# A change to a kernel

A Trainium2 kernel in raw Bass. Each change is traced through the code before it is run; then its result is given, and at the end why.

## The inputs

From the reference program:

~~~python
kernel_name = 'mk_gnn_resnorm_d4_gnn_r8_f2c5f4'
~~~

The reference program's inputs, by name, type and shape:

~~~text
x: float32 [12500, 64]
src: int32 [200000]
dst: int32 [200000]
edge_attr_64: float32 [200000, 64]
edge_type_8: int32 [200000]
edge_weight: float32 [200000]
L0_gnn_W_self: float32 [64, 64]
L0_gnn_W_neigh: float32 [64, 64]
L0_gnn_bias: float32 [64]
L1_gnn_W1: float32 [64, 64]
L1_gnn_b1: float32 [64]
L1_gnn_W2: float32 [64, 64]
L1_gnn_b2: float32 [64]
L2_gnn_W: float32 [64, 128]
L2_gnn_b: float32 [64]
L2_gnn_gamma: float32 [64]
L2_gnn_beta: float32 [64]
L3_gnn_W_self: float32 [64, 64]
L3_gnn_b_self: float32 [64]
L3_gnn_W: float32 [8, 64, 64]
L3_gnn_att_src: float32 [8, 64]
L3_gnn_att_dst: float32 [8, 64]
L3_gnn_bias: float32 [8, 64]
~~~

## The kernel

This version passes the check below. Parts that the changes do not touch are left out, as marked.

~~~python
import concourse.bass as bass
from concourse import mybir
from contextlib import ExitStack
N, E, D, R = 12500, 200000, 64, 8
P, S = 128, 8
GE = P * S
G = -(-E // GE)
EP = G * GE
Q = 4
IT = G // Q
W = 128
NW = -(-N // W)
NP = NW * W
FW = 32
BT = 7
NB = NW // BT
BC = BT * W
HB = BC // 2
# ... lines 19 to 24 stand in the diff
NCH = G // CH
CR = CH * R
H = 64
L = GE + 2 * H
LB = L + 8
LAG = 2 * CH + 4
BODY = 2 * CH
SETTLE = 2
BREAK = 2.0 ** 100
BIG = 1e37
NS_ROOTS = 4
NO_EDGE = -1e30
HE = GE // 2
EPS_LN = 1e-5
WEIGHTS = [("ws65", (65, 64)), ("wn", (64, 64)), ("w1", (64, 64)), ("b1", (64, 1)), ("w2b", (65, 64)),
           ("wi", (64, 64)), ("wj", (64, 64)), ("b2", (1, 64)), ("gamma", (64, 1)), ("beta", (64, 1)),
           ("wself", (64, 64)), ("bself", (1, 64)), ("wcat", (64, 512)), ("wrt", (64, 512)),
           ("att", (64, 16)), ("rbias", (1, 512))]
def program(nc, x, src_p, dst_p, type_p, weight_p, dst_f, type_f, dst_c, dst_w, type_w, edge_attr, weights, out):
    f32, i32, i16, bf16 = mybir.dt.float32, mybir.dt.int32, mybir.dt.int16, mybir.dt.bfloat16
# ... lines 45 to 52 stand in the diff
    with ExitStack() as ctx:
        sb = lambda n, s, d=f32: ctx.enter_context(nc.sbuf_tensor(n, s, d))
        ps = lambda n, s: ctx.enter_context(nc.psum_tensor(n, s, f32))
        sem = lambda n: ctx.enter_context(nc.semaphore(n))
        ident, iota = sb("ident", [128, 128]), sb("iota", [128, W])
        fine_col, node_col = sb("fine_col", [128, NP // FW]), sb("node_col", [128, NW])
        half_col = sb("half_col", [128, 2 * NW])
        rel_col = sb("rel_col", [128, R])
        wt = {n: sb("w_" + n, [128 if n == "wcat" else s[0], s[1]]) for n, s in WEIGHTS}
        wn66, wj66 = sb("wn66", [D + 2, D + 2]), sb("wj66", [D + 2, D])
        wj2, w12 = sb("wj2", [2 * D, D]), sb("w12", [2 * D, D])
        wd65, wself2 = sb("wd65", [65, D]), sb("wself2", [2 * D, D])
        sdw, brow = sb("sdw", [2 * D, 2 * R]), sb("brow", [1, HROW])
        ident_b = sb("ident_b", [HROW + 1, HROW])
        eps_col, root_table = sb("eps_col", [128, 1]), sb("root_table", [128, NS_ROOTS])
        idx = sb("idx", [P, Q, S], i32)
        gat = sb("gat", [P, Q, S, HROW])
        ea = sb("ea", [P, Q, S, D])
        msg = sb("msg", [P, 2, S, HROW])
# ... lines 72 to 78 left out
        sum_t = sb("sum_t", [128, NP + W - FW])
# ... lines 80 to 82 left out
        falls, falls_i = sb("falls", [P, 2]), sb("falls_i", [1, 1], i32)
        ones_col, blank = sb("ones_col", [128, 1]), sb("blank", [128, 1])
        ends_g, ends_i = sb("ends_g", [SG, 2, 2]), sb("ends_i", [SG, 4, 2], i32)
        wcols, wrows, wones = sb("wcols", [SG, 6, 2]), sb("wrows", [1, 8, G]), sb("wones", [1, G])
        wint = sb("wint", [1, 3, G], i32)
        xs, xt = sb("xs", [128, 2, BT, D]), sb("xt", [128, 2, BC])
        work = sb("work", [128, 4 * LB])
        def part_of(buf, at, *shape):
            size = 1
            for n in shape:
                size *= n
            flat, names = buf[:, at:at + size], "abc"[:len(shape)]
            return flat.rearrange(f"p ({' '.join(names)}) -> p {' '.join(names)}", **dict(zip(names, shape)))
        xd = part_of(work, 0, 2, BT, D + 1)
        ya, yb = part_of(work, 910, BT, D), part_of(work, 1358, BT, D)
        yo, stage = part_of(work, 1806, 2, BT, D), part_of(work, 2702, 2, BC)
# ... lines 99 to 107 stand in the diff
        dtab_v = [dtab, part_of(sum_t, 9000, NW, 2 * R)]
        src_i, type_i, dst_i = [trip_flat.bitcast(i32)[:, k * T:(k + 1) * T] for k in range(3)]
        dstn_i = scan_flat.bitcast(i32)[:, 0:T + H]
        dst16 = scan_flat[:, 2 * T:2 * T + T // 2].bitcast(i16)
        stat_i = oh[0:SG, :, :, :].rearrange("p a s w -> p (a s w)")[:, 0:2 * GE].bitcast(i32)
# ... lines 113 to 124 stand in the diff
        wide_last = spread_of(trip, 4328, 1)
        wide = [wide_most[:, s, :, :] for s in range(S - 1)] + [wide_last[:, 0, :, :]]
        wide_self = ea[:, :, :, :].rearrange("p q s d -> p (q s d)")[:, 2 * S * HROW:2 * S * HROW + S * CR]
        wide_self = wide_self.rearrange("p (s g r) -> p s g r", s=S, r=R)
        oht_tile = oht[:, :].rearrange("n (p s) -> n p s", s=S)
        any_cut = [sum_t[:, k * HE:(k + 1) * HE] for k in range(24)]
        any_score, any_self_row, any_type_i = any_cut[0], any_cut[1], any_cut[3].bitcast(i32)
        any_type, any_off, any_alpha = any_cut[4], any_cut[6], any_cut[7]
        any_mask, any_val = [sum_t[:, k * HE:(k + R) * HE].rearrange("p (r e) -> p r e", r=R) for k in (8, 16)]
        any_dst = drow[:, 0, 0:HE]
        any_max, any_self = dtab[:, :, 0:R], dtab[:, :, R:2 * R]
        any_den = part_of(trip_s, 0, NW, R)
        any_col = trip_s[:, NW * R:(NW + 1) * R].unsqueeze(1)
        any_row = ea[0:1, 0, :, :].rearrange("a s d -> a (s d)")[:, 0:HE]
        p_all = ps("p_all", [128, 4, 512])
        p_sum, p_tr = p_all[:, 0:2, :], p_all[:, 2:4, :]
# ... lines 141 to 148 left out
        y_bank = [p_a[:, 1, 0:4 * HROW].rearrange("p (t c) -> p t c", c=HROW),
                  p_b[:, 0, 0:3 * HROW].rearrange("p (t c) -> p t c", c=HROW)]
# ... lines 151 to 159 left out
        s_hest = [sem(f"s_hest{q}") for q in range(Q)]
        s_held = [sem(f"s_held{u}") for u in range(2)]
# ... lines 162 to 165 left out
        s_scan_copy = sem("s_scan_copy")
# ... lines 167 to 197 left out
        every_pass = [*s_idx, *s_gat, *s_free, *s_ea, *s_hest, *s_held, s_pre, s_msg, *s_oh[0], *s_oh[1], *s_oh[2],
                      *s_oh[3], *s_oh[5], *s_agg, *s_sum.values(), s_scan_copy, *s_drow, s_drused, s_shifted,
# ... lines 200 to 254 left out
        def group_windows(eng, table, g):
            v = eng.value_load(win[0:1, table, bass.ds(g, 1)], min_val=0, max_val=(NW * G << 16) - 1)
            return eng.snap((v >> 7) & 511), eng.snap((v & 127) + 1), eng.snap(v >> 16)
        def within(v, most):
            return nc.s_assert_within(v, 0, most, skip_runtime_bounds_check_because=(
                "a group's last window holds its largest dst, which is below NP"))
# ... lines 261 to 283 left out
        def rows(table, b):
            return table[bass.ds(b * BC, BC), :].rearrange("(t p) d -> p t d", p=W)
        def of_group(buf, g):
            return buf[:, bass.ds(g, 1), :].rearrange("p a s -> p (a s)")
        def bc(ap, *shape):
            return ap.to_broadcast(list(shape))
        def by_tile(ap, width):
            return bc(ap.unsqueeze(2), P, S, width)
        def nodes(b, width=BC, at=0):
            return bass.ds(b * BC + at, width)
# ... lines 294 to 298 left out
        def _(sp):
# ... lines 300 to 317 left out
            sp.dma_start(ident_b[HROW:HROW + 1, :], brow[0:1, :]).then_inc(s_patch, 16)
# ... lines 319 to 332 left out
            def dense_io(n):
# ... lines 334 to 338 left out
                def store(u, it, b):
                    if n in Y:
                        sp.dma_start(rows(Y[n], b), yo[:, u, :, :]).then_inc(s_yst[u], 16)
                    elif n == 4:
                        sp.dma_start(rel_d[bass.ds(b * BC * R, BC * R), :]
                                     .rearrange("(t p r) c -> p t (r c)", p=W, r=R),
                                     hst[:, u, :, :, :].rearrange("p t r c -> p t (r c)")).then_inc(s_yst[u], 16)
# ... lines 346 to 427 left out
            ea_slot = [ea[:, q, :, :].rearrange("p s d -> p (s d)") for q in range(Q)]
# ... lines 429 to 444 left out
            def reload(u, a):
                sp.dma_start(hre[:, u, :, :].rearrange("p s c -> p (s c)"),
                             he_d[bass.ds(a, 1), :, :].rearrange("a p e -> (a p) e")).then_inc(s_held[u], 16)
# ... lines 448 to 472 left out
            with sp.If(out_of_order(sp)):
# ... lines 474 to 516 left out
                for k in range(3):
                    with sp.Fori(0, G) as g:
                        for h in range(2):
                            e = g * GE + h * HE
                            sp.sem_clear(s_any_dma)
                            sp.dma_start(any_dst, dst16_d[bass.ds(e, HE)].unsqueeze(0).to_broadcast([128, HE]))\
                                .then_inc(s_any_dma, 16)
                            sp.dma_start(any_type_i, type_f[bass.ds(e, HE)].unsqueeze(0).to_broadcast([128, HE]))\
                                .then_inc(s_any_dma, 16)
                            for c, row in enumerate((any_score, any_self_row)):
                                sp.dma_start(row, score_d[c, bass.ds(e, HE)].unsqueeze(0).to_broadcast([128, HE]))\
                                    .then_inc(s_any_dma, 16)
                            sp.wait_ge(s_any_dma, 64)
                            sp.sem_inc(s_any_in, 1)
                            wait_reg(sp, s_any_used, g * 2 + (k * 2 * G + h + 1))
                            if k == 2:
                                sp.dma_start(alpha_d[bass.ds(e, HE)].unsqueeze(0), any_row).then_inc(s_any_dma, 16)
# ... lines 534 to 544 stand in the diff
            dense_io(5)
        @block.gpsimd
        def _(pool):
            nc.gpsimd.memset(ident[:, :], 0.0).then_inc(s_const, 1)
            pool.wait_ge(s_const, 1)
            exact = dict(allow_small_or_imprecise_dtypes=True)
            nc.gpsimd.affine_select(out=ident[:, :], in_=ident[:, :], compare_op=ALU.not_equal, fill=1.0, base=0,
                                    pattern=[[-1, 128]], channel_multiplier=1).then_inc(s_const, 1)
            nc.gpsimd.iota(iota[:, :], pattern=[[1, W]], base=0, channel_multiplier=0, **exact).then_inc(s_const, 1)
            nc.gpsimd.iota(fine_col[:, :], pattern=[[FW, NP // FW]], base=0, channel_multiplier=0, **exact)\
                .then_inc(s_const, 1)
            nc.gpsimd.iota(node_col[:, :], pattern=[[W, NW]], base=0, channel_multiplier=1, **exact)\
                .then_inc(s_const, 1)
            nc.gpsimd.iota(half_col[:, :], pattern=[[W // 2, 2 * NW]], base=0, channel_multiplier=1, **exact)\
                .then_inc(s_const, 1)
            nc.gpsimd.iota(rel_col[:, :], pattern=[[1, R]], base=0, channel_multiplier=0, **exact).then_inc(s_const, 1)
            def gather_pass(n, table, width):
                with pool.Fori(0, IT) as it:
                    for q in range(Q):
                        wait_reg(pool, s_idx[q], it * 16 + 16 * (1 + IT * n))
# ... lines 565 to 571 stand in the diff
                gather_pass(0, x, D)
                for n, table in ((1, x1_d), (2, x2_d)):
                    pool.wait_ge(s_table, n)
# ... lines 575 to 581 stand in the diff
                pool.sem_inc(s_redo, 1)
                pool.wait_ge(s_go, 1)
                all_gathers()
            with pool.Fori(0, NI) as it:
                for u in range(2):
                    for piece, (lo, hi) in enumerate(((0, 4), (4, BT))):
                        k, count = h_slot(5, hi - 1, it * 2 + u)
                        wait_reg(pool, s_hc[k], count + 1)
                        width = R * D // 2
                        v = self_h[u][:, lo:hi, :, :].rearrange("p t r d -> p t (r d)")
                        for step in range(3):
                            nc.gpsimd.tensor_tensor(v[:, :, 0:width], v[:, :, 0:width], v[:, :, width:2 * width], ALU.add)\
                                .then_inc(s_pch, 1)
                            wait_reg(pool, s_pch, it * 12 + (u * 6 + piece * 3 + step + 1))
                            width //= 2
        @block.scalar
        def _(act):
# ... lines 599 to 606 left out
            nc.scalar.activation(sum_t[0:D + 2, :], bc(blank[0:D + 2, :], D + 2, NP + W - FW), ACT.Copy).then_inc(s_again_exp, 1)
            def stage_in(n, width):
                def copies(it, u, b):
                    wait_reg(act, s_mm[n], b + 1)
                    nc.scalar.activation(stage[0:width, u, :], sum_t[0:width, nodes(b)], ACT.Copy)
# ... lines 612 to 614 left out
                    nc.scalar.activation(xt[0:D, u, :], p_tr_flat[0:D, 0:BC], ACT.Copy).then_inc(s_stage[n], 1)
                return copies
            def take_turned(n, u, b):
                pairs = BT // 2 * W
                wait_reg(act, s_tr[n], b + 1)
                nc.scalar.activation(xt[:, u, 0:pairs], turn_bank[n][u][:, 0:pairs], ACT.Copy)
                nc.scalar.activation(xt[0:D, u, pairs:pairs + W], turn_bank[n][u][0:D, pairs:pairs + W], ACT.Copy)\
# ... lines 622 to 652 left out
            def pass1(it, c):
                j, b, u = block_of(it, c)
                if live(c):
                    t = it * BODY + c
                    wait_for(act, s_pre, t + 1)
                    nc.scalar.activation(msg_d[:, c % 2, :, :], ea[:, c % Q, :, :], ACT.Relu).then_inc(s_msg, 1)
# ... lines 659 to 666 left out
            def turn2(u, b):
                wait_for(act, s_mm[2], b + 1)
                wait_for(act, s_tr[2], b + 3)
                nc.scalar.activation(stage[0:D + 1, u, :], p_tr_flat[0:D + 1, 0:BC], ACT.Copy)\
# ... lines 671 to 677 left out
            def layers34():
# ... lines 679 to 681 left out
                def scale_shift(it, u, b):
                    wait_reg(act, s_mid[3], b + 1)
                    nc.scalar.activation(stage[0:D, u, :], sum_t[0:D, nodes(b)], ACT.Identity,
# ... lines 685 to 690 left out
                def even_tiles(it, u, b):
                    wait_reg(act, s_yfree[4], b + 1)
                    for t in range(0, BT, 2):
                        k, count = h_slot(4, t, b)
                        wait_reg(act, s_h[k], count)
                        nc.scalar.activation(hst[:, u, t, :, 0:D], h_bank[4][k].rearrange("p (r d) -> p r d", r=R), ACT.Copy)\
                            .then_inc(s_hc[k], 1)
                    wait_reg(act, s_hc[k], count + 1)
                    act.sem_inc(s_act[4], 1)
                two_step(act, turned, even_tiles)
                act.wait_ge(s_zero, 2)
                below, above = dtab_v[1][0:64, :, :], dtab_v[1][64:128, 0:NW - 1, :]
                act.dma_start(below, dtab[64:128, :, :]).then_inc(s_shifted, 16)
                act.dma_start(above, dtab[0:64, 1:NW, :]).then_inc(s_shifted, 16)
                act.wait_ge(s_zero, 3)
            layers34()
            def free_slot(it, i):
                wait_for(act, s_scan_copy, it * BODY + (i + 1))
                wait_for(act, s_hest[i % Q], it * (16 * BODY // Q) + 16 * (i // Q + 1))
                act.sem_inc(s_free[i % Q], 1)
            def landed(it, i):
# ... lines 712 to 720 stand in the diff
                    wait_for(act, s_alpha, it * 2 + ((i - LAG) // CH + 1))
                wait_for(act, s_held[u], it * (8 * BODY) + 16 * ((i - LAG) // 2 + 1))
                if lo_a >= 2:
                    wait_for(act, s_agg[4], a - 1)
                for s in range(S):
                    ins = nc.scalar.activation(msg[:, u, s, 0:D], hre[:, u, s, 0:D], ACT.Identity,
                                               scale=edge_w[:, bass.ds(a, 1), s])
                ins.then_inc(s_msg, 1)
            to_chunk = lambda buf, at, n: buf[:, at:at + n].rearrange("q (p s) -> q p s", s=S)
            of_turned = lambda bank: bank.rearrange("q (s p) -> q p s", s=S)
            def evict_scores(k):
                wait_for(act, s_laid, k * 2 + 1)
                nc.scalar.activation(to_chunk(edge_s, H, GE), of_turned(p_tr_flat[0:CR, :]), ACT.Copy)
                nc.scalar.activation(to_chunk(edge_s, 0, H), of_turned(p_a[0:CR, 0, 0:H]), ACT.Copy)
                nc.scalar.activation(to_chunk(edge_s, H + GE, H), of_turned(p_a[0:CR, 0, H:2 * H]), ACT.Copy)\
# ... lines 736 to 754 left out
            with act.If(out_of_order(act)):
# ... lines 756 to 759 left out
                with act.Fori(0, IT) as it:
                    for q in range(Q):
                        wait_reg(act, s_pre, it * Q + (q + 1))
                        nc.scalar.activation(msg[:, q % 2, :, 0:D], ea[:, q, :, :], ACT.Relu).then_inc(s_msg, 1)
# ... lines 764 to 766 left out
                    wait_reg(act, s_mid[1], b + 1)
                    for h, bank in ((0, p_a), (1, p_b)):
                        ins = nc.scalar.activation(xt[0:D, u, h * HB:(h + 1) * HB], bank[0:D, u, 0:HB], ACT.Relu,
                                                   bias=wt["b1"][:, 0:1])
                    ins.then_inc(s_act[1], 1)
                two_step(act, hidden, roots(1, 1))
                with act.Fori(0, NI) as it:
                    for u in range(2):
                        b = act.snap(it * 2 + u)
                        wait_reg(act, s_mm[2], b + 1)
                        wait_reg(act, s_tr[2], b + 3)
                        nc.scalar.activation(stage[0:D + 1, u, :], p_tr_flat[0:D + 1, 0:BC], ACT.Copy)\
                            .then_inc(s_stage[2], 1)
                layers34()
                with act.Fori(0, IT) as it:
                    for q in range(Q):
# ... lines 783 to 791 stand in the diff
                act.wait_ge(s_again_exp, 2)
                nc.scalar.activation(any_den, any_self, ACT.Exp).then_inc(s_exp, 1)
                for k in range(2):
                    with act.Fori(0, G) as g:
                        _, cnt, cum = group_windows(act, 1, g)
                        for h in range(2):
                            with act.Fori(0, cnt) as i:
                                wait_reg(act, s_any_gap[k], cum * 2 + cnt * h + i + 1)
                                nc.scalar.activation(any_val, any_val, ACT.Exp).then_inc(s_any_exp[k], 1)
            act.wait_ge(s_sum[5], 1)
            turned_in, root = stage_in(5, HROW), roots(5, 1)
            for b in range(3):
                turned_in(b // 2, b % 2, b)
            with act.Fori(0, NI - 2) as it:
                for u in range(2):
# ... lines 807 to 813 left out
        def _(pe):
# ... lines 815 to 832 left out
            def sum_pass(n, width, ready, lhs):
                with pe.Fori(0, IT) as it:
                    for q in range(Q):
                        _, cnt, cum = group_windows(pe, 0, it * Q + q)
                        ready(it, q)
                        with pe.Fori(0, cnt) as k:
                            for s in range(S):
                                if s % (S // 2) == 0:
                                    pe.wait_ge(s_oh[n][s // (S // 2)], cum + k + 1)
                                ins = nc.tensor.matmul(p_sum[0:width, 0, 0:W], lhs(q, s), oh[:, 0, s, :],
                                                       start=(s == 0), stop=(s == S - 1))
                            ins.then_inc(s_agg[n], 1)
            def transposes(n, width, src):
                for t in range(BT):
                    ins = nc.tensor.transpose(p_tr[0:width, t // 4, (t % 4) * W:(t % 4 + 1) * W], src(t), ident[:, :])
                ins.then_inc(s_tr[n], 1)
            def tile(buf, u, t, k):
                return buf[0:k, u, t * W:(t + 1) * W]
# ... lines 851 to 856 left out
            def turn_pairs(n):
                def take(it, u, b):
                    wait_reg(pe, s_xs[u], it * 16 + 16 * (1 + NI * n))
                    wait_reg(pe, s_stage[n], b + 1)
                    for t in range(0, BT, 2):
                        pair = xs[:, u, t:min(t + 2, BT), :].rearrange("p t d -> p (t d)")
                        width = pair.shape[1]
                        ins = nc.tensor.transpose(turn_bank[n][u][0:width, t // 2 * W:(t // 2 + 1) * W], pair, ident[:, :])
# ... lines 865 to 900 left out
            def add_up(n, it, c, width, lhs):
# ... lines 902 to 906 left out
                for s in range(S):
                    if s % (S // 2) == 0:
                        wait_for(pe, s_oh[n][s // (S // 2)], t + 1)
                    ins = nc.tensor.matmul(p_sum[0:width, c % 2, 0:W], lhs(s), oh[:, c % 2, s, :],
# ... lines 911 to 929 left out
            def pass0(it, c):
                j, b, u = block_of(it, c)
                if live(c):
                    add_up(0, it, c, D + 2, lambda s: msg[:, c % 2, s, 0:D + 2])
# ... lines 934 to 948 left out
            def pass1(it, c):
                j, b, u = block_of(it, c)
                if live(c):
                    add_up_pairs(1, it, c, lambda s: pair_of(msg_d, c % 2, s))
                if j == 1:
                    turn_block(1, it, c, u, b)
                if j == 3:
                    wait_for(pe, s_stage[1], b + 2)
                    wait_for(pe, s_xfree[1], b + 2)
                    for h, bank in ((0, p_a), (1, p_b)):
                        nc.tensor.matmul(bank[0:D, 0, 0:HB], wt["w1"][:, :],
                                         stage[0:D, u, h * HB:(h + 1) * HB], start=True, stop=False)
                        ins = nc.tensor.matmul(bank[0:D, 0, 0:HB], w12[:, :],
                                               sum_t[:, nodes(b, HB, h * HB)], start=False, stop=True)
# ... lines 963 to 969 left out
            def pass2(it, c):
                j, b, u = block_of(it, c)
                if j == 3:
# ... lines 973 to 975 left out
                    for h, bank in ((0, p_a), (1, p_b)):
                        nc.tensor.matmul(bank[0:D, 0, 0:HB], wd65[:, :], stage[0:D + 1, u, h * HB:(h + 1) * HB],
                                         start=True, stop=False)
                        ins = nc.tensor.matmul(bank[0:D, 0, 0:HB], wj2[:, :], sum_t[:, nodes(b, HB, h * HB)],
                                               start=False, stop=True)
                    ins.then_inc(s_mm[2], 1)
                if live(c):
                    add_up_pairs(2, it, c, lambda s: pair_of(got, c % Q, s))
# ... lines 984 to 1008 left out
            def look(t):
                first, cnt, cum = group_windows(pe, 2, t)
                with pe.Fori(0, cnt) as k:
                    wait_reg(pe, s_oh[3][0], cum + k + 1)
                    w = within(first + k * 2, 2 * NW - 1)
                    table = dtab3.rearrange("p w v c k r -> p (w v) (c k r)")[:, bass.ds(w, 1), :]
                    table = table.rearrange("p a e -> p (a e)")
                    for s in range(S):
                        ins = nc.tensor.matmul(p_sum[:, 0, s * 6 * R:(s + 1) * 6 * R], oht_tile[:, :, s], table,
                                               start=True, stop=True)
                    ins.then_inc(s_agg[3], 1)
            def aggregate(a, u):
                wait_for(pe, s_msg, a + (2 * G + 1))
                wait_for(pe, s_more, a + 1)
                for s in range(S):
                    ins = nc.tensor.matmul(p_b[0:HROW, 0, 0:W], msg[:, u, s, :], oh[:, u, s, :],
# ... lines 1025 to 1029 left out
            def lay_scores(k):
# ... lines 1031 to 1033 left out
                width = H // S
                for side, at, some in ((0, 0, ident[:, P - width:P]), (1, 2, ident[:, 0:width])):
                    for s in range(S):
                        o = side * H + s * width
                        ins = turned(p_a[0:CR, 0, o:o + width], wide[s], at, some)
# ... lines 1039 to 1044 left out
            def back(buf, o):
                part = buf[:, H:H + GE].rearrange("q (p s) -> q p s", s=S)
# ... lines 1047 to 1070 left out
            with pe.If(out_of_order(pe)):
                pe.sem_inc(s_redo, 1)
                pe.wait_ge(s_go, 1)
                sum_pass(0, D + 2, lambda it, q: wait_reg(pe, s_msg, it * Q + (q + 1)), lambda q, s: msg[:, q % 2, s, 0:D + 2])
# ... lines 1075 to 1079 left out
                sum_pass(1, D, lambda it, q: wait_reg(pe, s_msg, it * Q + (G + q + 1)), lambda q, s: msg[:, q % 2, s, 0:D])
# ... lines 1081 to 1085 left out
                sum_pass(2, D, lambda it, q: wait_reg(pe, s_gat[q], it * 128 + 128 * (1 + 2 * IT)),
                         lambda q, s: got[:, q, s, :])
                pe.wait_ge(s_sum[2], 1)
                with pe.Fori(0, NI) as it:
                    for u in range(2):
# ... lines 1091 to 1096 left out
                        for h, bank in ((0, p_a), (1, p_b)):
                            nc.tensor.matmul(bank[0:D, u, 0:HB], wd65[:, :], stage[0:D + 1, u, h * HB:(h + 1) * HB],
                                             start=True, stop=False)
                            ins = nc.tensor.matmul(bank[0:D, u, 0:HB], wj66[:, :], sum_t[0:D + 2, nodes(b, HB, h * HB)],
# ... lines 1101 to 1111 left out
                sum_pass(5, HROW, lambda it, q: wait_reg(pe, s_msg, it * Q + (2 * G + q + 1)),
                         lambda q, s: msg[:, q % 2, s, :])
            def products5(it, u, b):
                wait_reg(pe, s_stage[5], b + 2)
                wait_reg(pe, s_xfree[5], b + 2)
                for t in range(BT):
                    nc.tensor.matmul(y_bank[t % 2][:, t // 2, :], tile(stage, u, t, HROW + 1), ident_b[:, :],
# ... lines 1119 to 1139 left out
        def _(dve):
# ... lines 1141 to 1157 left out
            vec.memset(msg[:, :, :, D + 1], 1.0).then_inc(s_vconst, 1)
# ... lines 1159 to 1163 left out
            for table, shift in ((0, 5), (1, 7), (2, 6)):
                lo, steps = ends_i[:, 2, :], ends_i[:, 3, :]
                ch(vec.tensor_single_scalar(lo, ends_i[:, 0, :], shift, op=ALU.arith_shift_right))
                ch(vec.tensor_copy(wcols[:, 2 * table, :], lo))
                ch(vec.scalar_tensor_tensor(out=steps, in0=wcols[:, 2 * table, :], scalar=-float(1 << shift),
                                            in1=ends_g[:, 1, :], op0=ALU.mult, op1=ALU.add))
                ch(vec.tensor_single_scalar(steps, steps, 7, op=ALU.arith_shift_right))
                ch(vec.tensor_copy(wcols[:, 2 * table + 1, :], steps))
# ... lines 1172 to 1180 left out
            for table in range(3):
                first, more, before, upto_g = (wrows[:, 2 * table, :], wrows[:, 2 * table + 1, :],
# ... lines 1183 to 1192 left out
                ch(vec.tensor_tensor(win[:, table, 0:G], wint[:, 0, :], wint[:, 2, :], ALU.bitwise_or))
# ... lines 1194 to 1200 left out
            ch.add(vec.tensor_copy(ident_b[:, :], ident[0:HROW + 1, 0:HROW]))
# ... lines 1202 to 1231 left out
            def order_of_edges():
# ... lines 1233 to 1238 left out
                ch(vec.scalar_tensor_tensor(out=early, in0=wrows[0:1, 0, CH + SETTLE + 1:G - CH + SETTLE + 1 + 1:CH],
                                            scalar=float(FW), in1=fine_col[0:1, BC // FW:NP // FW:BC // FW],
# ... lines 1241 to 1252 left out
            def sum_windows(n, width, g, first, cnt, cum):
                with dve.Fori(0, cnt) as k:
                    at = dve.snap(within(first + k * (W // FW), (NP - 1) // FW))
# ... lines 1256 to 1258 left out
                    part = sum_t[0:width, bass.ds(at * FW, W)]
                    vec.tensor_tensor(part, part, p_sum[0:width, 0, 0:W], ALU.add)
            def sum_pass(n, width, prepare, done=None):
                ch.start()
                ch.add(vec.tensor_copy(numbers, iota[0:P, :]))
                ch(vec.memset(sum_t[0:max(width, D + 2), :], 0.0))
                with dve.Fori(0, IT) as it:
                    for q in range(Q):
# ... lines 1267 to 1269 left out
                        sum_windows(n, width, g, first, cnt, cum)
# ... lines 1271 to 1273 left out
            def weighted(it, q, g):
                wait_reg(dve, s_gat[q], it * 16 * S + 16 * S)
                w = of_group(edge_w, g)
                vec.tensor_copy(msg[:, q % 2, :, D], w)
                vec.tensor_tensor(msg[:, q % 2, :, 0:D], got[:, q, :, :], by_tile(w, D), ALU.mult)\
# ... lines 1279 to 1294 left out
            def bank(p, u, width):
                return p[:, u, 0:BT * width].rearrange("p (t d) -> p t d", t=BT)
# ... lines 1297 to 1316 left out
            def add_up(n, it, c, width):
                t = it * BODY + (c - 1)
                if c % BODY == 0:
                    at_group[(c - 1) % 2] = within(group_windows(dve, 0, t)[0], (NP - 1) // FW)
                at = at_group[(c - 1) % 2]
                wait_for(dve, s_agg[n], t + 1)
                part = sum_t[0:width, bass.ds(at * FW, W)]
                return vec.tensor_tensor(part, part, p_sum[0:width, (c - 1) % 2, 0:W], ALU.add)
            def add_up_pairs(n, it, c):
                t = it * BODY + (c - 1)
                if c % BODY == 0:
                    at_group[(c - 1) % 2] = within(group_windows(dve, 0, t)[0], (NP - 1) // FW)
                at = at_group[(c - 1) % 2]
                wait_for(dve, s_agg[n], t + 1)
                for k in range(2):
                    part = sum_t[half(k), bass.ds(at * FW, W)]
# ... lines 1333 to 1336 left out
            def one_hots(n, it, c):
                t = it * BODY + c
                at = at_group[c % 2] = within(group_windows(dve, 0, t)[0], (NP - 1) // FW)
# ... lines 1340 to 1342 left out
            def start_pass(n, width):
# ... lines 1344 to 1348 left out
                else:
                    ch(vec.memset(sum_t[:, :], 0.0))
            def pass0(it, c):
                j, b, u = block_of(it, c)
                ch.start()
                if live(c):
# ... lines 1355 to 1357 left out
                    vec.tensor_copy(msg[:, c % 2, :, D], w)
                    vec.tensor_tensor(msg[:, c % 2, :, 0:D], got[:, q, :, :], by_tile(w, D), ALU.mult)\
# ... lines 1360 to 1402 left out
            def pass1(it, c):
                j, b, u = block_of(it, c)
                ch.start()
                if live(c):
# ... lines 1407 to 1409 left out
                    vec.tensor_tensor(ea[:, q, :, :], ea[:, q, :, :], got[:, q, :, :], ALU.add).then_inc(s_pre, 1)
# ... lines 1411 to 1428 left out
            def pass2(it, c):
# ... lines 1430 to 1458 left out
                if j == 4:
                    vec.tensor_copy(sum_t[0:D, nodes(b, HB)], p_a[0:D, 0, 0:HB])
                    vec.tensor_copy(sum_t[0:D, nodes(b, HB, HB)], p_b[0:D, 0, 0:HB]).then_inc(s_mid[2], 1)
            for n, width, take in ((0, D + 2, pass0), (1, D, pass1), (2, D, pass2)):
                start_pass(n, width)
# ... lines 1464 to 1473 left out
            def layers34():
                dve.wait_ge(s_mid[2], NB + 2)
                ch.start()
                for c in range(25):
                    ch.add(vec.bn_stats(out=bn[:, c, :], in_=sum_t[0:D, c * (N // 25):(c + 1) * (N // 25)]))
                ch.wait()
                ch(vec.bn_aggr(out=bnm[:, 0:2], in_=bn[:, :, :].rearrange("d c k -> d (c k)")))
                dve.sem_inc(s_bn, 1)
                dve.wait_ge(s_bnr, 1)
                ch(vec.reciprocal(bnm[:, 3:4], bnm[:, 2:3]))
                ch(vec.tensor_tensor(bnm[:, 3:4], bnm[:, 3:4], wt["gamma"][:, :], ALU.mult))
                ch(vec.tensor_tensor(bnm[:, 4:5], bnm[:, 0:1], bnm[:, 3:4], ALU.mult))
                ch(vec.tensor_tensor(bnm[:, 4:5], wt["beta"][:, :], bnm[:, 4:5], ALU.subtract))
                dve.sem_inc(s_bn, 1)
                def leaky(it, u, b):
                    wait_reg(dve, s_act[3], b + 1)
                    vec.scalar_tensor_tensor(out=xt[0:D, u, :], in0=stage[0:D, u, :], scalar=0.01,
                                             in1=stage[0:D, u, :], op0=ALU.mult, op1=ALU.max).then_inc(s_mid[3], 1)
# ... lines 1492 to 1499 stand in the diff
                        b = dve.snap(it * 2 + u)
                        ch.start()
                        wait_reg(dve, s_sd, b + 1)
                        for k in range(2):
                            ch.add(vec.tensor_copy(sd[:, k:BT:2, :], sd_bank[k]))
                        ch.wait()
                        dve.sem_inc(s_xfree[4], 1)
                        wait_reg(dve, s_yfree[4], b + 1)
                        for t in range(1, BT, 2):
                            k, count = h_slot(4, t, b)
                            wait_reg(dve, s_h[k], count)
                            vec.tensor_copy(hst[:, u, t, :, 0:D], h_bank[4][k].rearrange("p (r d) -> p r d", r=R))\
                                .then_inc(s_hc[k], 1)
                        table = dtab[:, bass.ds(b * BT, BT), :]
                        ch.add(vec.tensor_copy(hst[:, u, :, :, D], sd[:, :, 0:R]))
                        ch.add(vec.tensor_copy(table[:, :, 0:R], sd[:, :, R:2 * R]))
                        ch(vec.tensor_tensor(sd[:, :, 0:R], sd[:, :, 0:R], sd[:, :, R:2 * R], ALU.add))
                        ch(vec.scalar_tensor_tensor(out=table[:, :, R:2 * R], in0=sd[:, :, 0:R], scalar=0.2,
# ... lines 1518 to 1523 left out
                for v in range(2):
                    table = dtab_v[v].rearrange("p w (c r) -> p w c r", c=2)
                    if v == 0:
                        dve.wait_ge(s_shifted, 32)
                    for part in range(3):
                        ch(vec.tensor_copy(dtab3[:, :, v, :, part, :], table))
                        if part < 2:
                            ch(vec.tensor_tensor(table, table, dtab3[:, :, v, :, part, :], ALU.subtract))
# ... lines 1532 to 1536 left out
            ch(vec.memset(sum_t[0:HROW, :], 0.0))
            def look(t, u, loaded, meanwhile):
                first, cnt, cum = group_windows(dve, 2, t)
                ch(vec.tensor_tensor(toh[:, 0, :, :], by_tile(of_group(typef, t), R),
                                     bc(rel_col[0:P, :].unsqueeze(1), P, S, R), ALU.is_equal))
                wait_for(dve, s_drow[u], loaded)
                wait_for(dve, s_scan_copy, t + 1)
# ... lines 1544 to 1560 left out
            def shares(a, u):
                ch(vec.tensor_tensor(toh[:, 1, :, :], by_tile(of_group(typef, a), R),
                                     bc(rel_col[0:P, :].unsqueeze(1), P, S, R), ALU.is_equal))
                vec.tensor_tensor(msg[:, u, :, D:HROW], toh[:, 1, :, :], by_tile(of_group(edge_w, a), R), ALU.mult)\
# ... lines 1565 to 1568 left out
            def add_sums(a, at):
                wait_for(dve, s_agg[4], a + 1)
                part = sum_t[0:HROW, bass.ds(at * FW, W)]
                ch(vec.tensor_tensor(part, part, p_b[0:HROW, 0, 0:W], ALU.add))
# ... lines 1573 to 1597 left out
            def own_self(k):
                wait_for(dve, s_laid, k * 2 + 2)
                by_column = lambda buf: buf[:, mid].rearrange("q (p s) -> q s p", s=S)
# ... lines 1601 to 1636 left out
            def look_share_and_scan(it, i, lo):
# ... lines 1638 to 1640 left out
                if lo_a >= 1:
                    add_sums(a - 1, within(group_windows(dve, 0, a - 1)[0], (NP - 1) // FW))
# ... lines 1643 to 1645 left out
                if 0 <= lo_a + 1 < G:
                    at = within(group_windows(dve, 0, a + 1)[0], (NP - 1) // FW)
# ... lines 1648 to 1665 left out
            add_sums(G - 1, within(group_windows(dve, 0, G - 1)[0], (NP - 1) // FW))
            vec.memset(r1[:, :], 0.0).then_inc(s_sum[4], 1)
            def any_order(k):
                with dve.Fori(0, G) as g:
                    first, cnt, cum = group_windows(dve, 1, g)
                    for h in range(2):
# ... lines 1672 to 1678 left out
                        with dve.Fori(0, cnt) as i:
                            w = dve.snap(within(first + i, NW - 1))
                            node = lambda table: table[:, bass.ds(w, 1), :]
                            column = lambda table: bc(node(table).rearrange("p a r -> p (a r)").unsqueeze(2), 128, R, HE)
# ... lines 1683 to 1689 left out
                            if k == 0:
                                for row, table in ((any_score, any_max), (any_self_row, any_self)):
                                    ch2(vec.tensor_tensor(any_val, any_mask, wide(row), ALU.add))
                                    ch2(vec.tensor_reduce(out=any_col[:, 0, :], in_=any_val, op=ALU.max, axis=AX.X))
                                    ch2(vec.tensor_tensor(node(table), node(table), any_col, ALU.max))
# ... lines 1695 to 1702 left out
                            if k == 2:
                                ch2(vec.tensor_tensor(any_val, any_val, column(any_den), ALU.mult))
                                ch2(vec.tensor_reduce(out=any_off, in_=any_val.rearrange("p r e -> p e r"),
                                                      op=ALU.add, axis=AX.X))
                                ch2(vec.tensor_tensor(any_alpha, any_alpha, any_off, ALU.add))
                        if k == 2:
                            ch.start()
                            dve.sem_inc(s_any_acc, 1)
                            wait_reg(dve, s_any_sum, g * 2 + (h + 1))
                            ch(vec.tensor_copy(any_row, p_a[0:1, 0, 0:HE]))
                        dve.sem_inc(s_any_used, 1)
            def again(it, q, g):
                wait_reg(dve, s_held[q % 2], it * 32 + 16 * (q // 2 + 1))
                ch.start()
                ch(vec.tensor_tensor(toh[:, 0, :, :], by_tile(of_group(typef, g), R),
# ... lines 1718 to 1724 stand in the diff
            with dve.If(out_of_order(dve)):
                dve.wait_ge(s_sum[4], 1)
                dve.sem_inc(s_redo, 1)
                dve.wait_ge(s_go, 1)
                first_credits()
                ch.start()
                ch.add(vec.memset(xt[D:D + 1, :, :], 1.0))
                ch(vec.memset(msg[:, :, :, D + 1], 1.0))
                sum_pass(0, D + 2, weighted)
                with dve.Fori(0, NI) as it:
                    for u in range(2):
                        b = dve.snap(it * 2 + u)
                        ch.start()
                        wait_reg(dve, s_mm[0], b + 3)
                        own, nb = bank(p_a, u, D), bank(p_b, u, D + 2)
# ... lines 1740 to 1755 left out
                def prepare1(it, q, g):
                    wait_reg(dve, s_gat[q], it * 128 + 128 * (1 + IT))
                    wait_reg(dve, s_ea[q], it * 16 + 16)
                    vec.tensor_tensor(ea[:, q, :, :], ea[:, q, :, :], got[:, q, :, :], ALU.add).then_inc(s_pre, 1)
                sum_pass(1, D, prepare1)
                def add_sums(it, u, b):
                    wait_reg(dve, s_tr[1], b + 1)
                    vec.tensor_tensor(stage[0:D, u, :], p_tr_flat[0:D, 0:BC], sum_t[0:D, nodes(b)], ALU.add)\
# ... lines 1764 to 1777 left out
                def keep_h(it, u, b):
                    wait_reg(dve, s_mm[2], b + 3)
                    vec.tensor_copy(sum_t[0:D, nodes(b, HB)], p_a[0:D, u, 0:HB])
                    vec.tensor_copy(sum_t[0:D, nodes(b, HB, HB)], p_b[0:D, u, 0:HB]).then_inc(s_mid[2], 1)
# ... lines 1782 to 1804 left out
                sum_pass(5, HROW, again)
# ... lines 1806 to 1808 left out
            vec.memset(stage[D:HROW + 1, :, :], 1.0).then_inc(s_sum[5], 1)
            def scale_self(it, u, b, behind=None, settled=None):
                ch.start()
                wait_reg(dve, s_mid[5], b + 1)
                for k in range(2):
                    ch.add(vec.tensor_scalar(self_w[:, k:BT:2, :], y_bank[k][:, :, D:HROW], -1.0, 1.0, ALU.mult, ALU.add))
# ... lines 1815 to 1863 left out
def kernel(**inputs):
# ... lines 1865 to 1880 left out
    dst_h, kind_h = around(dst, (-1, 2 * NP)), around(kind, (0, 0))
# ... lines 1882 to 1896 left out
    args = [given("x", np.pad(i["x"], [(0, NP - N), (0, 0)])), given("src_p", grouped(src)), given("dst_p", grouped(dst)),
# ... lines 1898 to 1904 left out
~~~

## The check

Each version is built for the chip and then run in the instruction-level simulator with its race detector on. The run must end, and the outputs must be finite and agree with the reference within bounds. A version can fail by a data race, a semaphore race, a deadlock, NaN or inf, wrong values, a read of memory that it has not written, or a refusal by the build. The simulator fills memory that was never written with NaN and refuses most reads of bytes that still belong to an earlier tile. The race detector takes semaphore waits and drains, with what follows from them, as order. Queue order serves between TensorE's matmuls and transposes, except in the row-tile case below; on another engine it does not order a compute instruction's write after an earlier compute instruction's read, whatever the distance. It also counts as data races, when nothing orders them, two engines on one PSUM bank and 32-partition quadrant, reads included; two matmuls from different row tiles of one tiling mode into one bank and quadrant; and two Pool instructions in which different Q7 cores both read or both write the same 16 partitions, the cores being counted from each operand's start partition. A wait on an engine's compute instruction covers its earlier compute instructions. Most reads of SBUF or PSUM bytes last written under another tensor's name are refused, padding included.

## Change 1, to the kernel above

~~~diff
--- before.py
+++ after.py
@@ -19,6 +19,7 @@
 TAIL = N - (NB - 1) * BC
 TAIL_TILES, TAIL_ROWS = TAIL // W, TAIL % W
 HROW = 72
+TROW = D + 1
 T = EP // P
 SG = G // 2
 CH = 14
@@ -45,8 +46,8 @@
     ALU, ACT, AX = mybir.AluOpType, mybir.ActivationFunctionType, mybir.AxisListType
     dram = lambda n, s, d=f32: nc.dram_tensor(n, s, d, kind="Internal").ap()
     x1_d, x2_d, x3_d = dram("x1_d", (NP, D)), dram("x2_d", (NP, D)), dram("x3_d", (NP, D))
-    rel_d = dram("rel_d", (NP * R, HROW))
-    he_d = dram("he_d", (G, P, S * HROW))
+    rel_d = dram("rel_d", (NP * R, TROW))
+    he_d = dram("he_d", (G, P, S * TROW))
     key_d = dram("key_d", (P, G + Q, S), i32)
     dst16_d = dram("dst16_d", (EP + 2 * GE,), i16)
     score_d, alpha_d = dram("score_d", (2, EP)), dram("alpha_d", (EP,))
@@ -99,9 +100,9 @@
         r1, r2 = sb("r1", [128, BT]), sb("r2", [128, BT])
         sd, self_w = sb("sd", [128, BT, 2 * R]), sb("self_w", [128, BT, R])
         bn, bnm = sb("bn", [D, 25, 6]), sb("bnm", [D, 6])
-        tight = lambda buf, n: buf[:, :, :, :].rearrange("p q s c -> p (q s c)")[:, 0:n * S * D]\
+        tight = lambda buf, n, width: buf[:, :, :, :].rearrange("p q s c -> p (q s c)")[:, 0:n * S * width]\
             .rearrange("p (q s d) -> p q s d", q=n, s=S)
-        got, msg_d = tight(gat, Q), tight(msg, 2)
+        got, got_rel, msg_d = tight(gat, Q, D), tight(gat, Q, TROW), tight(msg, 2, D)
         pair_of = lambda buf, k, s: buf[:, k, s:s + 2, :].rearrange("p s d -> p (s d)")
         trip_flat, scan_flat = trip[0:P, :], trip_s[0:P, :]
         dtab3 = trip_s[:, :].bitcast(bf16).rearrange("p (w v c k r) -> p w v c k r", w=NW, v=2, c=2, k=3)
@@ -113,12 +114,12 @@
         stat_i = stat_i.rearrange("p (a e) -> p a e", a=2)
         self_h = [part_of(buf, 0, BT, R, D) for buf in (trip, trip_s)]
         self_y = [part_of(buf, BT * R * D, BT, D) for buf in (trip, trip_s)]
-        hst = sum_t[:, 0:2 * BT * R * HROW].rearrange("p (u t r c) -> p u t r c", u=2, t=BT, r=R)
+        hst = sum_t[:, 0:2 * BT * R * TROW].rearrange("p (u t r c) -> p u t r c", u=2, t=BT, r=R)
         score = part_of(trip, 0, G + 2, 2, S)
         near_dst, near_type = dtab[:, :, :].rearrange("p w c -> p (w c)")[0:CR, 0:LB], trip[0:CR, 3168:3168 + LB]
         near_dst_i, near_type_i = near_dst.bitcast(i32), near_type.bitcast(i32)
         edge_s, self_s, best = [work[0:CR, k * LB:(k + 1) * LB] for k in range(1, 4)]
-        hre = ea[:, :, :, :].rearrange("p q s d -> p (q s d)")[:, 0:2 * S * HROW]
+        hre = ea[:, :, :, :].rearrange("p q s d -> p (q s d)")[:, 0:2 * S * TROW]
         hre = hre.rearrange("p (u s c) -> p u s c", u=2, s=S)
         spread_of = lambda buf, at, n: buf[0:P, at:at + n * (CH + 2) * R].rearrange("p (s g r) -> p s g r", s=n, r=R)
         wide_most = spread_of(xs[:, :, :, :].rearrange("p u t d -> p (u t d)"), 0, S - 1)
@@ -534,11 +535,11 @@
                                 sp.wait_ge(s_any_dma, 80)
                 sp.dma_start(edge_w[:, 0:G, :], alpha_d.rearrange("(g p s) -> p g s", g=G, p=P)).then_inc(s_alphad, 16)
                 for u in range(2):
-                    sp.dma_start(gat[:, u, :, :].rearrange("p s c -> p (s c)"), he_d[u, :, :]).then_inc(s_held[u], 16)
+                    sp.dma_start(got_rel[:, u, :, :].rearrange("p s c -> p (s c)"), he_d[u, :, :]).then_inc(s_held[u], 16)
                 with sp.Fori(1, G // 2) as it:
                     for u in range(2):
                         wait_reg(sp, s_again, it * 2 + (u - 1))
-                        sp.dma_start(gat[:, u, :, :].rearrange("p s c -> p (s c)"),
+                        sp.dma_start(got_rel[:, u, :, :].rearrange("p s c -> p (s c)"),
                                      he_d[bass.ds(it * 2 + u, 1), :, :].rearrange("a p e -> (a p) e"))\
                             .then_inc(s_held[u], 16)
                 sp.wait_ge(s_again, G)
@@ -565,7 +566,7 @@
                         wait_reg(pool, s_free[q], it + (1 + IT * n))
                         for s in range(S):
                             nc.gpsimd.indirect_dma_start(
-                                out=gat[:, q, s, :] if width == HROW else got[:, q, s, :], out_offset=None, in_=table,
+                                out=got[:, q, s, :] if width == D else got_rel[:, q, s, :], out_offset=None, in_=table,
                                 in_offset=bass.IndirectOffsetOnAxis(ap=idx[:, q, s:s + 1], axis=0),
                             ).then_inc(s_gat[q], 16)
             def all_gathers():
@@ -575,7 +576,7 @@
                     gather_pass(n, table, D)
                 pool.wait_ge(s_table, 4)
                 pool.wait_ge(s_keyst, 32)
-                gather_pass(3, rel_d, HROW)
+                gather_pass(3, rel_d, TROW)
             all_gathers()
             with pool.If(out_of_order(pool)):
                 pool.dma_reset(range(s_gat[0].num, s_gat[0].num + Q))
@@ -712,9 +713,9 @@
                 q, t = i % Q, it * BODY + i
                 wait_for(act, s_gat[q], it * (128 * BODY // Q) + 128 * (i // Q + 1 + 3 * IT))
                 act.dma_start(he_d[bass.ds(t, 1), :, :].rearrange("a p e -> (a p) e"),
-                              gat[:, q, :, :].rearrange("p s c -> p (s c)")).then_inc(s_hest[q], 16)
+                              got_rel[:, q, :, :].rearrange("p s c -> p (s c)")).then_inc(s_hest[q], 16)
                 nc.scalar.activation(score[0:P, bass.ds(t + 1, 1), 0, :].rearrange("p a s -> p (a s)"),
-                                     gat[:, q, :, D], ACT.Copy).then_inc(s_scan_copy, 1)
+                                     got_rel[:, q, :, D], ACT.Copy).then_inc(s_scan_copy, 1)
             def weigh(it, i, lo_a):
                 a, u = it * BODY + (i - LAG), i % 2
                 if lo_a % CH == 0:
@@ -783,9 +784,9 @@
                         t = act.snap(it * Q + q)
                         wait_reg(act, s_gat[q], it * 128 + 128 * (1 + 3 * IT))
                         act.dma_start(he_d[bass.ds(t, 1), :, :].rearrange("a p e -> (a p) e"),
-                                      gat[:, q, :, :].rearrange("p s c -> p (s c)")).then_inc(s_hest[q], 16)
+                                      got_rel[:, q, :, :].rearrange("p s c -> p (s c)")).then_inc(s_hest[q], 16)
                         nc.scalar.activation(score[0:P, bass.ds(t + 1, 1), 0, :].rearrange("p a s -> p (a s)"),
-                                             gat[:, q, :, D], ACT.Copy).then_inc(s_scan_copy, 1)
+                                             got_rel[:, q, :, D], ACT.Copy).then_inc(s_scan_copy, 1)
                         wait_reg(act, s_scan_copy, it * Q + (q + 1))
                         wait_reg(act, s_hest[q], it * 16 + 16)
                         act.sem_inc(s_free[q], 1)
@@ -1492,8 +1493,6 @@
                 two_step(dve, leaky, finish(3, p_b))
                 ch.start()
                 dve.wait_ge(s_y[3], NB)
-                for u in range(2):
-                    ch(vec.memset(hst[:, u, :, :, D + 1:HROW], 0.0))
                 dve.sem_inc(s_zero, 1)
                 with dve.Fori(0, NI) as it:
                     for u in range(2):
@@ -1718,7 +1717,7 @@
                                      bc(rel_col[0:P, :].unsqueeze(1), P, S, R), ALU.is_equal))
                 alpha = of_group(edge_w, g)
                 vec.tensor_tensor(msg[:, q % 2, :, D:HROW], toh[:, 0, :, :], by_tile(alpha, R), ALU.mult)
-                vec.tensor_tensor(msg[:, q % 2, :, 0:D], gat[:, q % 2, :, 0:D], by_tile(alpha, D), ALU.mult)\
+                vec.tensor_tensor(msg[:, q % 2, :, 0:D], got_rel[:, q % 2, :, 0:D], by_tile(alpha, D), ALU.mult)\
                     .then_inc(s_msg, 1)
                 wait_reg(dve, s_msg, it * Q + (2 * G + q + 1))
                 dve.sem_inc(s_again, 1)
~~~

### Trace

1. Hunks in order.
 - `TROW = D + 1` is 65; `HROW` stays 72.
 - `rel_d` becomes (100352, 65); `he_d` becomes (196, 128, 520).
 - `tight` takes a width; `got_rel` is a new view of `gat`.
 - `hst` becomes 2·7·8·65 = 7280 columns of `sum_t`.
 - `hre` becomes 2·8·65 = 1040 columns of `ea`.
 - SP's redo reloads write `got_rel`.
 - Pool gathers write `got_rel` at width 65; pass 3 passes `TROW`.
 - ACT `landed` and its redo twin read `got_rel`.
 - DVE loses two memsets of `hst[..., D + 1:HROW]` ahead of `sem_inc(s_zero, 1)`.
 - DVE `again` reads `got_rel`.

2. Shapes of the view. `gat` holds 4·8·72 = 2304 columns per partition. `got_rel` uses 4·8·65 = 2080, so slot q is [520q, 520q+520): 0–519, 520–1039, 1040–1559, 1560–2079. `got_rel[:, q, :, :]` flattens to 520 contiguous elements, matching `S * TROW` in `he_d`. `he_d[u, :, :]` is (128, 520), and `he_d[bass.ds(t, 1), ...]` rearranged is also (128, 520). The shapes agree on all three DMA forms.

3. Which view does each gather choose? `out=got[:, q, s, :] if width == D else got_rel[:, q, s, :]`. Passes 0, 1 and 2 give width 64 and take `got`; pass 3 gives 65 and takes `got_rel`. The table of pass 3 is `rel_d` with 65-wide rows, so each index reaches one row of 65 and the destination takes 65. With n = 3 the counts are still 8 DMAs of 16 per slot and trip, which is the 128 in `wait_for(act, s_gat[q], ... 128 * (i // Q + 1 + 3 * IT))`. A 260-byte row is short of the 512 B line rate, which is a matter of speed only.

4. Does changing the slot pitch between passes 2 and 3 let a gather overwrite a neighbour still being read? `got` slot 1 is [512, 1024), while `got_rel` slot 0 ends at 520, so slot 0's own credit does not cover the eight columns 512–519. But `pool.wait_ge(s_table, 4)` stands before `gather_pass(3, rel_d, TROW)`. The relation table depends on h, which depends on every pass 2 sum: `layers34` starts at `dve.wait_ge(s_mid[2], NB + 2)`, and the PE matmuls that read `got` in pass 2 feed that. The old pitch of 576 overlapped neighbours too (slot 1 was [576, 1152), over `got` slots 1 and 2), and the same table dependence held it. Closed by the `s_table` wait, whose increment is left out but whose meaning is the finished table in DRAM.

5. Within pass 3 the slots are disjoint. A slot has two readers, the `he_d` store and the ACT score copy. `free_slot` waits `s_scan_copy` to `it * BODY + (i + 1)` and `s_hest[i % Q]` to `it * (16 * BODY // Q) + 16 * (i // Q + 1)` before `act.sem_inc(s_free[i % Q], 1)`. For i = 0 that is 1 and 16; for i = 5 it is 6 and 32. Both readers are complete before Pool refills. The redo loop waits both as well, with `it * Q + (q + 1)` and `it * 16 + 16`.

6. Contents of a row. The writers of `hst` in layer 4 are ACT for even t, columns 0:D; DVE for odd t (1, 3, 5), columns 0:D; and DVE for all t, `hst[:, u, :, :, D]` from `sd[:, :, 0:R]`. Even t is 0, 2, 4, 6. All 65 columns of all seven tiles and eight relations are written, on 128 partitions. The SP store takes `hst[:, u, :, :, :]` as p t (r c) = 520 per tile; `rel_d` gives (r c) = 8·65 = 520. Nothing unwritten is stored, so the removed zeros had served only columns that no longer exist.

7. Does the smaller `hst` meet another view? u = 0 is [0, 3640) and u = 1 is [3640, 7280). `dtab_v[1]` lies at 9000 to 10568 in `sum_t`: no overlap. Columns 7280–8063 are no longer touched by layer 4, but the later `ch(vec.memset(sum_t[0:HROW, :], 0.0))` rewrites the whole row before the final sums.

8. `hre` is [0, 1040) of `ea`'s 2048 flat columns. `wide_self` still begins at 2·8·72 = 1152 and ends at 1152 + 8·112 = 2048. There is a gap of 112 columns, with no new overlap. `reload` writes `hre[:, u]`, 520 wide, from a 520-wide row; `weigh` reads `hre[:, u, s, 0:D]`. Columns D:HROW of `msg` come from `shares`, not from `hre`, so leaving `msg` at 72 is consistent with `msg[:, u, s, :]` in `aggregate`.

9. The removed memsets. Each stood inside `ch(...)`, whose body is left out; by its use it waits for the instruction, and that wait also covered earlier DVE work before `dve.sem_inc(s_zero, 1)`. Is order lost? A bare `sem_inc` is a sequencer instruction, and the Trainium skill's PSUM page says such an increment on the sequencer does not signal completion of earlier engine work. What remains in front is `dve.wait_ge(s_y[3], NB)`.
 Among what is released is the first write of `hst` over `sum_t`. The earlier accesses to `sum_t` in layers 3 and 4 are DVE `bn_stats`, closed by `ch.wait()`, and the ACT reads in `scale_shift`. `leaky` waits `s_act[3]` to b + 1, up to 14, so DVE has those ACT reads behind it before its own `hst` writes. ACT's own later writes follow through `s_mid[3]`, PE's layer 3 transposes, `s_y[3]` and `s_zero`. None of these needs the memset.

10. Was some PSUM read or `yo` write by DVE in `finish(3, p_b)` ordered only by the memset? `finish` and the increment of `s_y[3]` are left out. The wait for NB = 14 is one per block; if the increment is carried by DVE's result that SP stores, it covers all 14 blocks' DVE work, the last included. The printed lines show nothing against that. The later `hst` copies on DVE wait `s_h[k]` themselves, so PE's writes of the banks come first.

11. Counts on `s_zero`. The memsets incremented nothing printed except the chain's own count. `dve.sem_inc(s_zero, 1)` stays, so `act.wait_ge(s_zero, 2)` and `(s_zero, 3)` see the same totals. `ch.start()` is now followed by the loop's `ch.start()` with no instruction of the chain between them. No outstanding chain increment is left to race with a reset, and no wait was coded on the two counts apart from the chain.

12. Redo path. SP fills `got_rel` slots 0 and 1 and increments `s_held[u]`. `again` waits `it * 32 + 16 * (q // 2 + 1)` and reads `got_rel[:, q % 2, :, 0:D]`, the same slot and pitch. The refill for `it` = 1, u = 0 waits `s_again` ≥ 1, and `again` increments it only after waiting `s_msg` from its own multiply. The last fills are groups 194 and 195, inside 196.

13. Operand legality. ACT reads `got_rel[:, q, :, D]`, 8 elements at step 65 fp32, and DVE reads 3-D patterns; every start is a multiple of 4 bytes and partitions come from dim 0 only. SBUF allocations do not grow. No tensor changes its name, only views within `gat`, `ea` and `sum_t`.

14. Weighing. The riskiest new access is the first pass 3 gather over columns 512–519 of the old slot 1, closed by `pool.wait_ge(s_table, 4)`. Next is the bare `sem_inc(s_zero, 1)`, held by `dve.wait_ge(s_y[3], NB)`, whose producer is not printed. Shapes, coverage and counts all agree. The forecast is that the version passes, with the residual risk in that removed wait.

Verdict before the run: it passes the check (chance of passing: 87 in 100).

### Result

The version passed the check. It also gave the right result on a Trainium2 chip.

## Why change 1 passed

A near version read memory that it had not written, or went out of bounds:

~~~text
RuntimeError: Attempt to read data for sbuf tensor gat (id: 40) accessed memory that's partially uninitialized
~~~

From that version to this one (the hunks that bear on the fault; 3 others are left out):

~~~diff
--- before.py
+++ after.py
@@ -48,5 +48,5 @@
     x1_d, x2_d, x3_d = dram("x1_d", (NP, D)), dram("x2_d", (NP, D)), dram("x3_d", (NP, D))
     rel_d = dram("rel_d", (NP * R, TROW))
-    he_d = dram("he_d", (G, P, S * HROW))
+    he_d = dram("he_d", (G, P, S * TROW))
     key_d = dram("key_d", (P, G + Q, S), i32)
     dst16_d = dram("dst16_d", (EP + 2 * GE,), i16)
@@ -101,7 +101,7 @@
         sd, self_w = sb("sd", [128, BT, 2 * R]), sb("self_w", [128, BT, R])
         bn, bnm = sb("bn", [D, 25, 6]), sb("bnm", [D, 6])
-        tight = lambda buf, n: buf[:, :, :, :].rearrange("p q s c -> p (q s c)")[:, 0:n * S * D]\
+        tight = lambda buf, n, width: buf[:, :, :, :].rearrange("p q s c -> p (q s c)")[:, 0:n * S * width]\
             .rearrange("p (q s d) -> p q s d", q=n, s=S)
-        got, msg_d = tight(gat, Q), tight(msg, 2)
+        got, got_rel, msg_d = tight(gat, Q, D), tight(gat, Q, TROW), tight(msg, 2, D)
         pair_of = lambda buf, k, s: buf[:, k, s:s + 2, :].rearrange("p s d -> p (s d)")
         trip_flat, scan_flat = trip[0:P, :], trip_s[0:P, :]
@@ -567,5 +567,5 @@
                         for s in range(S):
                             nc.gpsimd.indirect_dma_start(
-                                out=got[:, q, s, :] if width == D else gat[:, q, s, 0:width], out_offset=None, in_=table,
+                                out=got[:, q, s, :] if width == D else got_rel[:, q, s, :], out_offset=None, in_=table,
                                 in_offset=bass.IndirectOffsetOnAxis(ap=idx[:, q, s:s + 1], axis=0),
                             ).then_inc(s_gat[q], 16)
@@ -714,7 +714,7 @@
                 wait_for(act, s_gat[q], it * (128 * BODY // Q) + 128 * (i // Q + 1 + 3 * IT))
                 act.dma_start(he_d[bass.ds(t, 1), :, :].rearrange("a p e -> (a p) e"),
-                              gat[:, q, :, :].rearrange("p s c -> p (s c)")).then_inc(s_hest[q], 16)
+                              got_rel[:, q, :, :].rearrange("p s c -> p (s c)")).then_inc(s_hest[q], 16)
                 nc.scalar.activation(score[0:P, bass.ds(t + 1, 1), 0, :].rearrange("p a s -> p (a s)"),
-                                     gat[:, q, :, D], ACT.Copy).then_inc(s_scan_copy, 1)
+                                     got_rel[:, q, :, D], ACT.Copy).then_inc(s_scan_copy, 1)
             def weigh(it, i, lo_a):
                 a, u = it * BODY + (i - LAG), i % 2
@@ -785,7 +785,7 @@
                         wait_reg(act, s_gat[q], it * 128 + 128 * (1 + 3 * IT))
                         act.dma_start(he_d[bass.ds(t, 1), :, :].rearrange("a p e -> (a p) e"),
-                                      gat[:, q, :, :].rearrange("p s c -> p (s c)")).then_inc(s_hest[q], 16)
+                                      got_rel[:, q, :, :].rearrange("p s c -> p (s c)")).then_inc(s_hest[q], 16)
                         nc.scalar.activation(score[0:P, bass.ds(t + 1, 1), 0, :].rearrange("p a s -> p (a s)"),
-                                             gat[:, q, :, D], ACT.Copy).then_inc(s_scan_copy, 1)
+                                             got_rel[:, q, :, D], ACT.Copy).then_inc(s_scan_copy, 1)
                         wait_reg(act, s_scan_copy, it * Q + (q + 1))
                         wait_reg(act, s_hest[q], it * 16 + 16)
~~~

The easiest place to break was the padding of each gathered row. `rel_d` rows are now 65 wide, so a store that still took 72 columns per row would read seven that no pass 3 gather fills.

This version packs the rows. `got_rel` gives slot q the columns 520q to 520q + 519. The eight gathers into `got_rel[:, q, s, :]` fill all of them, and the store to `he_d` reads exactly those after `s_gat[q]`.

The near version gathered into `gat[:, q, s, 0:width]` but stored `gat[:, q, :, :]`. Passes 0 to 2 write through `got`, flat columns 0 to 2047 of 2304, so old bytes cover the padding of slots 0 to 2. In slot 3, row s starts at 1728 + 72s. The padding of rows 4 to 7 (2081–2087, 2153–2159, 2225–2231, 2297–2303) was never written. The message says "partially uninitialized" for `gat`. The read is likely ACT's store in `landed` at slot 3, since the score copy takes only column D, which is gathered. The rule that refuses such a read is the check's own.

One level earlier, `hst` is also 65 wide. ACT, DVE and the `sd` copy write every column, so the removed zero memsets leave no hole.

The trace in hindsight. The forecast was right. Steps 2, 3 and 6 decided it: 520-column slots, 65-wide gathers and full rows in `hst`. Together they imply that the store reads only gathered bytes, but no step says so or tests the old padding in columns 2048 to 2303 of `gat`. Step 14 instead ranks the overlap at columns 512–519 as riskiest, while the near run failed on padding. One claim is false: step 14 calls the access to columns 512–519 new, but the old slot 0 was columns 0 to 575, so its pass 3 gathers wrote them too. Steps 4, 9 and 10 rested on left-out increments of `s_table` and `s_y[3]`, and steps 9 and 11 on the unseen body of `ch`. The pass, with the race detector on, settles for the simulator that removing the memsets left no race there on the path that ran. The chip run gave the right result.

To carry over. When rows in a padded buffer are narrowed, compare the columns each producer fills with the columns each whole-row store or reload reads, and check whether older writes cover the padding only in some slots.
